# A change to a kernel

A Trainium2 kernel in raw Bass for eight cores. Each change is traced through the code before it is run; then its result is given, and at the end why.

## The inputs

From the reference program:

~~~python
kernel_name = 'mk_seq_postln_d1_jaxref_1024_821260'
def setup_inputs(seed: int = 0):
    np.random.seed(seed)
    _w = jnp.asarray
    def _L0_attn_setup():
        import jax, jax.numpy as jnp
        import numpy as np
        from math import sqrt
        DIM, RANK, NHEADS = (1024, 64, 16)
        B, T = (2, 2048)
        key = jax.random.key(seed)
        kx, kq, kk, kv = jax.random.split(key, 4)
        QK_a = sqrt(6.0 / (RANK + DIM))
        VO_a = sqrt(6.0 / (NHEADS * DIM + DIM))
        x = jax.random.normal(kx, (B, T, DIM), dtype=jnp.float32)
        Q = jax.random.uniform(kq, (NHEADS, RANK, DIM), jnp.float32, -QK_a, QK_a)
        K = jax.random.uniform(kk, (NHEADS, RANK, DIM), jnp.float32, -QK_a, QK_a)
        VO = jax.random.uniform(kv, (NHEADS, DIM, DIM), jnp.float32, -VO_a, VO_a)
        return {'x': x, 'Q': Q, 'K': K, 'VO': VO}
    _L0_attn_in = _L0_attn_setup()
    def _L0_ffn_setup():
        import jax, jax.numpy as jnp
        import numpy as np
        D_MODEL, D_FF, RANK = (1024, 4096, 256)
        B, S = (4, 4096)
        key = jax.random.key(seed)
        ks = jax.random.split(key, 7)
        return {'x': jax.random.normal(ks[0], (B, S, D_MODEL), dtype=jnp.float32), 'U1': jax.random.normal(ks[1], (D_MODEL, RANK), dtype=jnp.float32) * 0.02, 'V1': jax.random.normal(ks[2], (RANK, D_FF), dtype=jnp.float32) * 0.02, 'b1': jnp.zeros((D_FF,), dtype=jnp.float32), 'U2': jax.random.normal(ks[3], (D_FF, RANK), dtype=jnp.float32) * 0.02, 'V2': jax.random.normal(ks[4], (RANK, D_MODEL), dtype=jnp.float32) * 0.02, 'b2': jnp.zeros((D_MODEL,), dtype=jnp.float32)}
    _L0_ffn_in = _L0_ffn_setup()
    _d = {
        "L0_attn_x": _L0_attn_in["x"],
        "L0_attn_Q": _L0_attn_in["Q"],
        "L0_attn_K": _L0_attn_in["K"],
        "L0_attn_VO": _L0_attn_in["VO"],
        "L0_ffn_U1": _L0_ffn_in["U1"],
        "L0_ffn_V1": _L0_ffn_in["V1"],
        "L0_ffn_b1": _L0_ffn_in["b1"],
        "L0_ffn_U2": _L0_ffn_in["U2"],
        "L0_ffn_V2": _L0_ffn_in["V2"],
        "L0_ffn_b2": _L0_ffn_in["b2"],
    }
    _x0 = _d["L0_attn_x"]
    _d["L0_attn_x"] = jax.random.normal(jax.random.fold_in(jax.random.key(seed), 1), (4, 4096, 1024), dtype=_x0.dtype)
    del _x0
    return _d
~~~

## The kernel

This version passes the check below. Parts that the changes do not touch are left out, as marked.

~~~python
import contextlib
import numpy as np
import concourse.bass as bass
import concourse.mybir as mybir
from concourse.bass_utils import run_bass_kernel_spmd
F32 = mybir.dt.float32
BF = mybir.dt.bfloat16
ACT = mybir.ActivationFunctionType
ALU = mybir.AluOpType
D = 1024
T = 4096
TQ = 2048
NH = 16
R = 64
NB = 4
TB = 512
NTT = TB // 128
NUC = T // 128
NDC = D // 128
DFF = 4096
RK = 256
NFT = DFF // 128
EPS = 1e-5
# ... lines 24 to 30 stand in the diff
    x = nc.dram_tensor("x", [T, D], F32, kind="ExternalInput").ap()
    q_in = nc.dram_tensor("q", [NH, R, D], F32, kind="ExternalInput").ap()
    k_in = nc.dram_tensor("k", [NH, R, D], F32, kind="ExternalInput").ap()
    vo_in = nc.dram_tensor("vo", [NH, D, D], F32, kind="ExternalInput").ap()
    u1_in = nc.dram_tensor("u1", [D, RK], F32, kind="ExternalInput").ap()
    v1_in = nc.dram_tensor("v1", [RK, DFF], F32, kind="ExternalInput").ap()
    b1_in = nc.dram_tensor("b1", [DFF], F32, kind="ExternalInput").ap()
    u2_in = nc.dram_tensor("u2", [DFF, RK], F32, kind="ExternalInput").ap()
    v2_in = nc.dram_tensor("v2", [RK, D], F32, kind="ExternalInput").ap()
# ... lines 40 to 82 stand in the diff
        s_idn = sem("s_idn")
        s_kld = [sem(f"s_kld{i}") for i in range(4)]
        s_qld = [sem(f"s_qld{i}") for i in range(4)]
        s_xld = [sem(f"s_xld{i}") for i in range(8)]
        s_tp = sem("s_tp")
        s_tpe = sem("s_tpe")
# ... lines 89 to 94 stand in the diff
        s_nM = sem("s_nM")
        s_f = sem("s_f")
        s_ex = sem("s_ex")
# ... lines 98 to 104 stand in the diff
        s_vol = [sem("s_vol0"), sem("s_vol1")]
        s_vog = sem("s_vog")
        s_voe = sem("s_voe")
        s_xa = [sem(f"s_xa{tt}") for tt in range(NTT)]
# ... lines 109 to 111 left out
        s_eps1 = sem("s_eps1")
        s_rs1 = sem("s_rs1")
        s_h1 = sem("s_h1")
# ... lines 115 to 124 stand in the diff
        s_pve = sem("s_pve")
        s_hm = sem("s_hm")
        s_gl = sem("s_gl")
# ... lines 128 to 135 left out
        s_nmr = sem("s_nmr")
        s_o3 = sem("s_o3")
        s_y = [sem(f"s_y{b}") for b in range(NB)]
# ... lines 139 to 145 stand in the diff
            vo_sb = vo_t.ap()
            pT = [sb("pT0", [128, NDC * TB], BF), sb("pT1", [128, NDC * TB], BF)]
            att = sb("att", [128, NTT * D], F32)
            nm = [sb("nm0", [128, NST], F32), sb("nm1", [128, NST], F32)]
            nM = sb("nM", [128, NST], F32)
            f0 = sb("f0", [128, NST], F32)
            z = [sb("z0", [128, NST], F32), sb("z1", [128, NST], F32)]
            Z = sb("Z", [128, NST], F32)
            rz = sb("rz", [128, NST], F32)
            h1b = sb("h1b", [128, D], BF)
            b1sb = sb("b1sb", [128, NFT], F32)
            bst = sb("bst", [128, 24], F32)
            mv = sb("mv", [128, 8], F32)
# ... lines 159 to 172 stand in the diff
            NHC = 6
            Hc = [x_tok.ap()[:, 22528 + 512 * i:22528 + 512 * (i + 1)] for i in range(NHC)]
            p1 = [x_tok.ap()[:, 25600 + 1024 * i:25600 + 1024 * (i + 1)] for i in range(2)]
            q2 = [x_tok.ap()[:, 27648 + 1024 * i:27648 + 1024 * (i + 1)] for i in range(2)]
            def vo_step(m, s):
                return (0, 1, 0, 1, 2, 3, 2, 3)[s], (0, 0, 1, 1, 1, 1, 0, 0)[s] ^ (m % 2)
            idn = sb("idn", [128, 128], BF)
            wst = [ET[0].ap()[:, 0:8192], ET[0].ap()[:, 8192:16384]]
            xT = [ET[1].ap()[:, i * 4096:(i + 1) * 4096] for i in range(4)]
            xT.append(att.ap()[:, 0:2048].bitcast(BF))
            slot = [att.ap()[:, 2048 + 256 * i:2048 + 256 * (i + 1)].bitcast(BF)
                    for i in range(NSL)]
            def wT(kind, pr):
                if kind == "K":
                    return vo_sb[:, pr * D:(pr + 1) * D]
                return pT[pr // 4].ap()[:, (pr % 4) * D:(pr % 4 + 1) * D]
            def res(b, tt):
                if b == 3:
                    return att.ap()[:, tt * D:(tt + 1) * D]
# ... lines 192 to 199 stand in the diff
            pv = [stH.enter_context(nc.psum_tensor(f"pv{i}", [128, 512], F32))
                  for i in range(2)]
            pst = [ps_sc.ap()[:, i * 512:(i + 1) * 512].bitcast(BF) for i in range(4)]
# ... lines 203 to 212 stand in the diff
                a = att.ap()[:, tt * D:(tt + 1) * D]
                e.tensor_scalar(a, a, mv.ap()[:, 2 * tt:2 * tt + 1], rstd.ap()[:, tt:tt + 1],
                                ALU.subtract, ALU.mult).then_inc(s_h1, 1)
                e.wait_ge(s_h1, k + 1)
                if b < NB - 1:
                    if k >= 1:
                        e.wait_ge(s_hbst, 16 * k)
                    e.tensor_copy(h1b.ap()[:, :], a).then_inc(s_h1b, 1)
                else:
                    e.wait_ge(s_attg, 8 * NM)
                    e.tensor_copy(h1b3[:, tt * D:(tt + 1) * D], a).then_inc(s_h1b, 1)
            def tensor_a(e):
                def burst(q):
                    hd, tt, half = q // 8, (q % 8) // 2, q % 2
                    if q % 8 == 0:
                        e.wait_ge(s_hld[hd % 2], 64 * (hd // 2 + 1))
                    if q >= 1:
                        e.wait_ge(s_ex, q)
                    else:
                        e.wait_ge(s_tpe, len(tile_no))
                    for c in range(2):
                        for hf in range(2):
                            r0 = 64 * hf
                            mm = e.matmul(
                                ps_sc.ap()[:, hf * 1024 + c * 512:hf * 1024 + c * 512 + 512],
                                xqh[hd % 2].ap()[r0:r0 + 64, tt * 128:(tt + 1) * 128],
                                xkh[hd % 2].ap()[r0:r0 + 64,
                                                 half * 1024 + c * 512:
                                                 half * 1024 + c * 512 + 512],
                                start=True, stop=True)
                            if c == 1:
                                mm.then_inc(s_sc, 1)
# ... lines 245 to 262 stand in the diff
                    tt, eh = vo_step(m, s)
                    w = vo_sb if m < NM - 1 else vo_last
                    if s == 0:
                        e.wait_ge(s_pTe, 8 * (m + 1))
                    if s in (0, 2):
                        if m < NM - 1:
# ... lines 269 to 273 left out
                    for dc in range(NDC):
                        v0 = (eh * NDC + dc) * 512
                        mm = e.matmul(pv[vi % 2].ap()[:, 0:512],
                                      pT[m % 2].ap()[:, dc * 512 + tt * 128:
                                                     dc * 512 + (tt + 1) * 128],
                                      w[:, v0:v0 + 512],
                                      start=(dc == 0), stop=(dc == NDC - 1))
                        if dc == NDC - 1:
                            mm.then_inc(s_vog, 1)
                def transpose_tile(t):
                    n, kind, i = tile_no[t], t[0], t[1]
# ... lines 285 to 287 left out
                    else:
                        e.wait_ge((s_kld if kind == "k" else s_qld)[i // 2], 16)
                        src, col = wst[0 if kind == "k" else 1], i * D
                    if n >= 4:
                        e.wait_ge(s_tpe, n - 3)
                    for dc in range(NDC):
                        tp = e.transpose(pst[n % 4][:, dc * 128:(dc + 1) * 128],
                                         src[:, col + dc * 128:col + (dc + 1) * 128],
                                         idn.ap()[:, :])
                        if dc == NDC - 1:
                            tp.then_inc(s_tp, 1)
                def project(t):
                    n, (kind, i, pr) = proj_no[t], t
                    e.wait_ge(s_tpe, max(tile_no["x", 4 * i + 3], tile_no[kind.lower(), pr]) + 1)
                    if n >= 4:
                        e.wait_ge(s_pje, n - 3)
                    for dc in range(NDC):
                        mm = e.matmul(pp[n % 4].ap()[:, 0:512],
                                      wT(kind, pr)[:, dc * 128:(dc + 1) * 128],
                                      xT[i % NXT][:, dc * 512:(dc + 1) * 512],
# ... lines 308 to 313 stand in the diff
                        transpose_tile(t)
                    elif t[0] == "B":
                        burst(t[1])
                    else:
                        project(t)
                for m in range(NM + 1):
                    for s in range(8):
                        if m < NM:
# ... lines 322 to 327 stand in the diff
                tensor_ffn(e)
            def tensor_ffn(e):
                def bank(n):
                    if n >= 2:
                        e.wait_ge(s_pve, n - 1)
                    else:
                        e.wait_ge(s_voe, 8 * NM - 1 + n)
# ... lines 335 to 341 stand in the diff
                        mm = e.matmul(o, U1sb.ap()[:, dc * RK + rt * 128:dc * RK + rt * 128 + 128],
                                      hT[b][:, dc * 512:(dc + 1) * 512],
                                      start=(dc == 0), stop=(dc == NDC - 1))
                        if dc == NDC - 1:
                            mm.then_inc(s_pvg, 1)
                def v1(F):
                    b, ft = F // NFT, F % NFT
                    if ft == 0:
                        e.wait_ge(s_pve, pv_no("u1", b, 1) + 1)
                        e.wait_ge(s_w[1], 16)
                    if ft == 16:
                        e.wait_ge(s_w[2], 16)
# ... lines 354 to 360 stand in the diff
                        mm = e.matmul(ps_sc.ap()[:, (F % 4) * 512:(F % 4) * 512 + 512],
                                      w[:, c:c + 128], p1[b % 2][:, rc * 512:(rc + 1) * 512],
                                      start=(rc == 0), stop=(rc == 1))
                        if rc == 1:
                            mm.then_inc(s_hm, 1)
                def u2(F):
# ... lines 367 to 388 stand in the diff
                                      V2sb.ap()[:, r2 * D + dh * 512:r2 * D + dh * 512 + 512],
# ... lines 390 to 395 stand in the diff
                    v1(F)
                for F in range(NB * NFT):
                    b, ft = F // NFT, F % NFT
                    if F + 3 < NB * NFT:
                        v1(F + 3)
# ... lines 401 to 406 stand in the diff
                    v2(NB - 1, i)
            def scalar_a(e):
                for t, n in tile_no.items():
                    kind, i = t
                    e.wait_ge(s_tp, n + 1)
                    if kind != "x":
                        e.copy(wT(kind.upper(), i), pst[n % 4]).then_inc(s_tpe, 1)
                    else:
                        c, j = i // 4, i % 4
                        if j == 0 and c >= NXT:
                            e.wait_ge(s_pj, last_use(c - NXT) + 1)
                        e.copy(xT[c % NXT].rearrange("p (dc t) -> p dc t", dc=NDC)[
# ... lines 419 to 429 stand in the diff
                        e.wait_ge(s_nM, n + 1)
# ... lines 431 to 438 stand in the diff
                        if m >= NH and 0 <= turn < 8:
                            b, tt = m // NH - 1, turn // 2
                            rows = slice(b * 512 + tt * 128, b * 512 + (tt + 1) * 128)
                            if turn % 2 == 0:
                                e.wait_ge(s_h1b, 4 * b + tt + 1)
                                e.dma_start(h1_d[rows, :], att.ap()[:, tt * D:(tt + 1) * D]
                                            ).then_inc(s_h1st, 16)
                                e.dma_start(hb_d[rows, :], h1b.ap()[:, :]
                                            ).then_inc(s_hbst, 16)
                            else:
                                e.wait_ge(s_h1st, 16 * (4 * b + tt + 1))
# ... lines 450 to 455 stand in the diff
                    ft = F % NFT
                    e.wait_ge(s_hm, F + 1)
                    if F >= NHC:
                        e.wait_ge(s_u2, 2 * (F - NHC + 1))
                    e.activation(Hc[F % NHC], ps_sc.ap()[:, (F % 4) * 512:(F % 4) * 512 + 512],
                                 ACT.Gelu_apprx_tanh, bias=b1sb.ap()[:, ft:ft + 1]
                                 ).then_inc(s_gl, 1)
                for tt in range(NTT):
                    e.wait_ge(s_nmr, tt + 1)
                    r = res(NB - 1, tt)
                    e.activation(r, r, ACT.Identity, bias=nmr.ap()[:, tt:tt + 1],
                                 scale=rstd.ap()[:, tt:tt + 1]).then_inc(s_o3, 1)
            def vector_a(e):
                def ln1_stats(b, s):
# ... lines 470 to 472 left out
                    e.bn_stats(bst.ap()[:, b0 + 6 * eh:b0 + 6 * eh + 6],
                               att.ap()[:, tt * D + eh * 512:tt * D + eh * 512 + 512]
# ... lines 475 to 481 left out
                def norm(n):
                    e.wait_ge(s_ex, 2 * n + 2)
                    e.scalar_tensor_tensor(st(Z, n), st(z[0], n), st(f0, n), st(z[1], n),
# ... lines 485 to 490 stand in the diff
                    e.tensor_reduce(st(nm[half], n), ps_sc.ap()[:, :],
                                    axis=mybir.AxisListType.X, op=ALU.max, negate=True
                                    ).then_inc(s_mx, 1)
# ... lines 494 to 513 stand in the diff
                    else:
                        e.tensor_copy(slot[n % NSL], pp[n % 4].ap()[:, 0:512]
                                      ).then_inc(s_pje, 1)
                for t in order:
                    if t[0] in "KQ":
                        projected(t)
                    elif t[0] == "B":
                        burst(t[1])
                for m in range(NM + 1):
                    for s in range(8):
                        if m < NM:
                            gi = 8 * m + s
                            e.wait_ge(s_attg, gi + 1)
                            if m >= 2 and s == 0:
                                e.wait_ge(s_vog, 8 * (m - 1))
                            e.tensor_copy(pT[m % 2].ap()[:, s * 512:(s + 1) * 512],
                                          pa[gi % 2].ap()[:, 0:512]).then_inc(s_pTe, 1)
                        if m >= 1:
# ... lines 532 to 537 left out
                            e.wait_ge(s_vog, vi + 1)
# ... lines 539 to 556 left out
            def vector_ffn(e):
                def u1_evict(b):
                    if b >= 2:
                        e.wait_ge(s_hm, NFT * (b - 1))
                    for rt in range(2):
                        n = pv_no("u1", b, rt)
                        e.wait_ge(s_pvg, n + 1)
                        e.tensor_copy(p1[b % 2][:, rt * 512:(rt + 1) * 512],
                                      pv[n % 2].ap()[:, 0:512]).then_inc(s_pve, 1)
                def q2_evict(b):
                    e.wait_ge(s_u2, 2 * NFT * (b + 1))
                    if b >= 2:
                        e.wait_ge(s_pvg, pv_no("v2", b - 2, 7) + 1)
                    for r2 in range(2):
                        e.tensor_copy(q2[b % 2][:, r2 * 512:(r2 + 1) * 512],
                                      pa[r2].ap()[:, 0:512]).then_inc(s_q2e, 1)
# ... lines 573 to 578 left out
                def v2_evict(b):
                    e.wait_ge(s_hres, 4 * (b + 1))
                    for i in range(8):
# ... lines 582 to 585 left out
                        e.wait_ge(s_pvg, n + 1)
                        e.tensor_tensor(r, pv[n % 2].ap()[:, 0:512], r, ALU.add
                                        ).then_inc(s_pve, 1)
                        e.wait_ge(s_pve, n + 1)
                        b0 = 12 * (tt % 2)
                        e.bn_stats(bst.ap()[:, b0 + 6 * dh:b0 + 6 * dh + 6], r).then_inc(s_bn2, 1)
                        if dh == 1:
# ... lines 593 to 595 left out
                            if tt >= 1 and b < NB - 1:
                                norm2(b, tt - 1)
                    if b < NB - 1:
                        norm2(b, 3)
                u1_evict(0)
                for tt in range(NTT):
                    ln1_normalise(e, NB - 1, tt)
                for b in range(NB):
                    if b >= 1:
# ... lines 605 to 610 stand in the diff
                v2_evict(NB - 1)
            def sync_a(e):
                def load_head(hd):
                    b, h = hd // NH, hd % NH
                    pr, hh = h // 2, h % 2
                    if hd >= 2:
# ... lines 617 to 627 stand in the diff
                                    ).then_inc(s_hld[hd % 2], 16)
# ... lines 629 to 634 stand in the diff
                    for tt in range(NTT):
# ... lines 636 to 668 stand in the diff
                                ).then_inc(s_hrl[b % 2], 16)
# ... lines 670 to 681 stand in the diff
                            e.wait_ge(s_o, 4 * b + tt + 1)
                        else:
# ... lines 684 to 689 left out
                for b in range(NB):
                    e.wait_ge(s_y[b], 64)
            def gpsimd_a(e):
# ... lines 693 to 715 left out
                def add_b2(b):
                    if b < NB - 1:
                        e.wait_ge(s_hrl[b % 2], 16 * (b // 2 + 1))
                    for tt in range(NTT):
                        if b == NB - 1:
                            e.wait_ge(s_h1b, 4 * b + tt + 1)
# ... lines 722 to 728 left out
                def load_w(k, src_t, i, done):
                    e.dma_start(wst[k][:, i * 2 * D:(i + 1) * 2 * D].rearrange(
                        "p (pr d) -> p pr d", pr=2),
                        src_t.rearrange("h r d -> (h r) d")[i * 256:(i + 1) * 256, :].rearrange(
                            "(pr p) d -> p pr d", p=128)).then_inc(done[i], 16)
                load_x(0)
                e.memset(idn.ap()[:, :], 1.0).then_inc(s_one, 1)
                e.wait_ge(s_one, 1)
                e.affine_select(idn.ap()[:, :], idn.ap()[:, :], [[1, 128]], ALU.is_equal, 0.0,
# ... lines 738 to 742 left out
                    load_w(1, q_in, i, s_qld)
                for i in range(2, 8):
# ... lines 745 to 760 stand in the diff
                    e.dma_start(
                        w[:, eh * 4096:(eh + 1) * 4096].rearrange("p (dc e) -> p dc e", dc=NDC),
                        vo_in[m % NH, :, eh * 512:(eh + 1) * 512].rearrange(
                            "(dc p) e -> p dc e", p=128)).then_inc(done[eh], 16)
                load_vo(0, 0, vo_sb, s_vod)
                load_vo(0, 1, vo_sb, s_vod)
                for m in range(1, NM - 1):
# ... lines 768 to 772 left out
                    e.wait_ge(s_vog, 8 * (m - 1) + 6)
                    load_vo(m, m % 2, vo_sb, s_vod)
                    if ln:
                        root1(b, 2)
                    e.wait_ge(s_vog, 8 * (m - 1) + 8)
                    load_vo(m, 1 - m % 2, vo_sb, s_vod)
                    if ln:
                        root1(b, 3)
                e.wait_ge(s_sc, 2 * NQ)
# ... lines 782 to 792 stand in the diff
                load_vo(NM - 1, 0, vo_last, s_vol)
                e.dma_start(V1a.rearrange("p (rc f) -> p rc f", rc=2),
                            v1_in[:, 0:2048].rearrange("(rc p) f -> p rc f", p=128)
                            ).then_inc(s_w[1], 16)
                e.wait_ge(s_attg, 8 * NM)
                e.dma_start(V1b.rearrange("p (rc f) -> p rc f", rc=2),
                            v1_in[:, 2048:4096].rearrange("(rc p) f -> p rc f", p=128)
                            ).then_inc(s_w[2], 16)
                e.dma_start(b2row, b2_in.rearrange("(o d) -> o d", o=1).to_broadcast([128, D])
                            ).then_inc(s_b2, 16)
                for tt in range(NTT):
                    root1(NB - 1, tt)
# ... lines 805 to 807 left out
                for tt in range(NTT):
# ... lines 809 to 822 left out
def kernel(L0_attn_x, L0_attn_Q, L0_attn_K, L0_attn_VO,
           L0_ffn_U1, L0_ffn_V1, L0_ffn_b1, L0_ffn_U2, L0_ffn_V2, L0_ffn_b2):
    xs = np.ascontiguousarray(np.asarray(L0_attn_x, dtype=np.float32))
    Q = np.ascontiguousarray(np.asarray(L0_attn_Q, dtype=np.float32))
    K = np.ascontiguousarray(np.asarray(L0_attn_K, dtype=np.float32))
# ... lines 828 to 852 left out
~~~

## The check

Each version is built for the chip and then run in the instruction-level simulator with its race detector on. The run must end, and the outputs must be finite and agree with the reference within bounds. A version can fail by a data race, a semaphore race, a deadlock, NaN or inf, wrong values, a read of memory that it has not written, or a refusal by the build. The simulator fills memory that was never written with NaN and refuses most reads of bytes that still belong to an earlier tile. The race detector takes semaphore waits and drains, with what follows from them, as order. Queue order serves between TensorE's matmuls and transposes, except in the row-tile case below; on another engine it does not order a compute instruction's write after an earlier compute instruction's read, whatever the distance. It also counts as data races, when nothing orders them, two engines on one PSUM bank and 32-partition quadrant, reads included; two matmuls from different row tiles of one tiling mode into one bank and quadrant; and two Pool instructions in which different Q7 cores both read or both write the same 16 partitions, the cores being counted from each operand's start partition. A wait on an engine's compute instruction covers its earlier compute instructions. Most reads of SBUF or PSUM bytes last written under another tensor's name are refused, padding included.

## Change 1, to the kernel above

~~~diff
--- before.py
+++ after.py
@@ -24,7 +24,9 @@
 QK_SCALE = 1.0 / 32.0
 NM = NB * NH
 NQ = 8 * NM
-LEAD = 11
+LEAD = 10
+NSH = 4
+NSD = 4
 NST = 16
 def build_nc():
     nc = bass.Bass("TRN2", target_bir_lowering=False)
@@ -40,43 +42,62 @@
     b2_in = nc.dram_tensor("b2", [D], F32, kind="ExternalInput").ap()
     xk_d = nc.dram_tensor("xk_d", [NH // 2, 2, 128, T // 2], BF, kind="Internal").ap()
     xq_d = nc.dram_tensor("xq_d", [NH // 2, 128, TQ], BF, kind="Internal").ap()
+    et_d = nc.dram_tensor("et_d", [2, NSD, 128, T // 2], BF, kind="Internal").ap()
     h1_d = nc.dram_tensor("h1_d", [TQ, D], F32, kind="Internal").ap()
     hb_d = nc.dram_tensor("hb_d", [TQ, D], BF, kind="Internal").ap()
     y = nc.dram_tensor("y", [TQ, D], F32, kind="ExternalOutput").ap()
     sem = nc.alloc_semaphore
     with contextlib.ExitStack() as stA:
         x_tok = stA.enter_context(nc.sbuf_tensor("x_tok", [128, NUC * D], BF))
-        order = []
-        order += [("x", j) for j in range(4)]
+        order = [("x", j) for j in range(4)] + [("k", 0), ("k", 1)]
         for pr in range(8):
-            order += [("k", pr), ("K", 0, pr)]
+            order += [("K", 0, pr)]
+            order += [("k", pr + 2)] if pr < 6 else []
         order += [("x", 4 + j) for j in range(4)]
-        order += [("K", 1, pr) for pr in range(8)]
         for pr in range(8):
-            order += [("q", pr), ("Q", 0, pr), ("Q", 1, pr)]
-        order += [("x", 8 + j) for j in range(4)]
+            order += [("K", 1, pr)]
+            order += [("q", (pr - 1) // 2)] if pr in (1, 3, 5) else []
         for pr in range(8):
-            order += [("K", 2, pr), ("Q", 2, pr)]
-            if pr >= 4:
-                order += [("x", 8 + pr)]
-        for i in range(3, 8):
-            order += [("K", i, 0)]
-            if i < 7:
-                order += [("x", 4 * (i + 1) + j) for j in range(4)]
-        n_early = len(order)
-        order += [("K", i, pr) for pr in range(1, 8) for i in range(3, 8)]
-        order += [("Q", 3, pr) for pr in range(8)]
+            order += [("Q", 0, pr), ("Q", 1, pr)]
+            order += [("q", pr + 3)] if pr < 5 else []
+            order += [("x", 8 + pr - 4)] if pr >= 4 else []
+        for pr in range(8):
+            order += [("K", 2, pr), ("x", 12 + pr), ("Q", 2, pr)]
+        rest = [("K", i, pr) for pr in range(1, 8) for i in range(3, 8)]
+        rest += [("Q", 3, pr) for pr in range(8)]
+        fill = [("K", 3, 0), ("K", 4, 0)] + rest[:2]
+        order += [fill[0], ("x", 20), ("x", 21), fill[1], ("x", 22), ("x", 23),
+                  fill[2], ("x", 24), ("x", 25), ("K", 5, 0), ("x", 26), ("x", 27),
+                  fill[3], ("x", 28), ("x", 29), ("K", 6, 0), ("x", 30), ("x", 31)]
+        rest = rest[2:]
+        order += [rest[0], rest[5], ("K", 7, 0)]
+        rest = rest[1:5] + rest[6:]
+        n_early = len([t for t in order if t[0] in "KQ"])
         late = []
-        for j, t in enumerate(order[n_early:]):
-            if j >= 6 and (j - 6) % 3 == 0 and (j - 6) // 3 < LEAD:
-                late.append(("B", (j - 6) // 3))
+        for j, t in enumerate(rest):
+            if j >= 5 and (j - 5) % 3 == 0 and (j - 5) // 3 < LEAD:
+                late.append(("B", (j - 5) // 3))
             late.append(t)
-        order = order[:n_early] + late
+        order = order + late
         tile_no = {t: n for n, t in enumerate(t for t in order if t[0] in "kqx")}
         proj_no = {t: n for n, t in enumerate(t for t in order if t[0] in "KQ")}
         NPJ = len(proj_no)
         NSL = 8
         NXT = 5
+        def stored(e, n):
+            if n < n_early:
+                e.wait_ge(s_sl[n % NSL], 16 * (n // NSL + 1))
+            else:
+                first = n_early + (n % NSL - n_early) % NSL
+                e.wait_ge(s_sw[n % NSL], 16 * ((n - first) // NSL + 1))
+        def store(e, t):
+            n, (kind, i, pr) = proj_no[t], t
+            e.wait_ge(s_pje, n + 1)
+            if kind == "K":
+                dst = xk_d[pr, i // 4, :, (i % 4) * 512:(i % 4 + 1) * 512]
+            else:
+                dst = xq_d[pr, :, i * 512:(i + 1) * 512]
+            return dst
         def last_use(i):
             return max(n for t, n in proj_no.items() if t[1] == i)
         s_one = sem("s_one")
@@ -89,6 +110,7 @@
         s_pj = sem("s_pj")
         s_pje = sem("s_pje")
         s_sl = [sem(f"s_sl{i}") for i in range(NSL)]
+        s_sw = [sem(f"s_sw{i}") for i in range(NSL)]
         s_hld = [sem("s_hld0"), sem("s_hld1")]
         s_sc = sem("s_sc")
         s_mx = sem("s_mx")
@@ -98,7 +120,12 @@
         s_rs = sem("s_rs")
         s_Z = sem("s_Z")
         s_rz = sem("s_rz")
-        s_tr = [sem("s_tr0"), sem("s_tr1")]
+        s_tb = [sem("s_tb0"), sem("s_tb1")]
+        s_ts = [sem("s_ts0"), sem("s_ts1")]
+        s_sh = [sem("s_sh0"), sem("s_sh1")]
+        s_hrw = [sem(f"s_hrw{b}") for b in range(3)]
+        s_htp = sem("s_htp")
+        s_hte = sem("s_hte")
         s_attg = sem("s_attg")
         s_pTe = sem("s_pTe")
         s_vod = [sem("s_vod0"), sem("s_vod1")]
@@ -115,10 +142,10 @@
         s_h1b = sem("s_h1b")
         s_h1st = sem("s_h1st")
         s_hbst = sem("s_hbst")
-        s_w = [sem(n) for n in ("s_wU1", "s_wV1a", "s_wV1b", "s_wU2a", "s_wU2b", "s_wV2")]
+        s_w = [sem(n) for n in ("s_wU1", "s_wV1a", "s_wV1b", "s_wU2a", "s_wU2b", "s_wU2c",
+                                 "s_wU2d", "s_wV2")]
         s_b1 = sem("s_b1")
         s_b2 = sem("s_b2")
-        s_hT = [sem(f"s_hT{b}") for b in range(NB)]
         s_hrl = [sem("s_hrl0"), sem("s_hrl1")]
         s_hres = sem("s_hres")
         s_pvg = sem("s_pvg")
@@ -139,7 +166,8 @@
         with contextlib.ExitStack() as stH:
             sb = lambda name, shape, dt: stH.enter_context(nc.sbuf_tensor(name, shape, dt))
             ET = [sb("ET0", [128, NUC * TB], BF), sb("ET1", [128, NUC * TB], BF)]
-            Es = [sb("Es0", [128, T], BF), sb("Es1", [128, T], BF)]
+            Es = [sb("Es0", [128, T // 2], BF), sb("Es1", [128, T // 2], BF)]
+            Et = [sb("Et0", [128, T // 2], BF), sb("Et1", [128, T // 2], BF)]
             xkh = [sb("xkh0", [128, T // 2], BF), sb("xkh1", [128, T // 2], BF)]
             xqh = [sb("xqh0", [128, TB], BF), sb("xqh1", [128, TB], BF)]
             vo_t = sb("vo_sb", [128, 2 * NDC * 512], BF)
@@ -159,14 +187,16 @@
             rstd = sb("rstd", [128, 4], F32)
             negh = sb("negh", [128, 1], F32)
             nmr = sb("nmr", [128, 4], F32)
-            U2sb = [Es[0], Es[1]]
+            U2sb = [Es[0], Es[1], Et[0], Et[1]]
             U1sb, V2sb = xkh[0], xkh[1]
             vo_last = ET[0].ap()[:, 0:8192]
             hT = [ET[0].ap()[:, 8192:12288], ET[1].ap()[:, 0:4096],
                   ET[1].ap()[:, 4096:8192], ET[1].ap()[:, 8192:12288]]
             V1a = ET[0].ap()[:, 12288:16384]
             V1b = x_tok.ap()[:, 0:4096]
-            h1b3 = ET[1].ap()[:, 12288:16384]
+            h1row = [vo_sb[:, 0:4096], vo_sb[:, 4096:8192], pT[0].ap()[:, :],
+                     ET[1].ap()[:, 12288:16384]]
+            h1b3 = h1row[3]
             hres = [x_tok.ap()[:, 4096:4096 + 8192].bitcast(F32),
                     x_tok.ap()[:, 12288:12288 + 8192].bitcast(F32)]
             b2row = x_tok.ap()[:, 20480:20480 + 2048].bitcast(F32)
@@ -192,8 +222,10 @@
                 return hres[b % 2][:, tt * D:(tt + 1) * D]
             def pv_no(kind, b, i):
                 if kind == "u1":
-                    return (0, 2, 4, 14)[b] + i
-                return (6, 16, 24, 32)[b] + i
+                    return (0, 2, 8, 18)[b] + i
+                if kind == "t3":
+                    return 4 + i
+                return (10, 20, 28, 36)[b] + i
             ps_sc = stH.enter_context(nc.psum_tensor("ps_sc", [128, 2048], F32))
             pa = [stH.enter_context(nc.psum_tensor(f"pa{i}", [128, 512], F32))
                   for i in range(2)]
@@ -203,10 +235,14 @@
             pp = [pa[0], pa[1], pv[0], pv[1]]
             def st(t, n):
                 return t.ap()[:, n % NST:n % NST + 1]
-            def es_half(n, half):
-                return Es[n % 2].ap().rearrange("p (hf u) -> p hf u", hf=2)[
-                    :, :, half * 1024:(half + 1) * 1024]
-            sc_view = ps_sc.ap().rearrange("p (hf u) -> p hf u", hf=2)
+            def tiles_of(w):
+                return w.rearrange("p (dc t) -> p dc t", dc=NDC)
+            def key_chunk(JJ):
+                half, J = JJ // 16, JJ % 16
+                return 16 * (J // 8) + 8 * half + J % 8
+            def et_chunk(hd, JJ):
+                return ET[hd % 2].ap().rearrange("p (ti J q) -> p ti J q", J=NUC, q=32)[
+                    :, :, JJ, :]
             def ln1_normalise(e, b, tt):
                 k = 4 * b + tt
                 e.wait_ge(s_rs1, k + 1)
@@ -245,18 +281,19 @@
                 def att_group(m, s):
                     gi = 8 * m + s
                     if s == 0:
-                        e.wait_ge(s_tr[0], 32 * (2 * m + 2))
-                        e.wait_ge(s_tr[1], 32 * (2 * m + 2))
+                        e.wait_ge(s_sh[0], NSH * 16 * 4 * (m + 1))
+                        e.wait_ge(s_sh[1], NSH * 16 * 4 * (m + 1))
                     if gi >= 2:
                         e.wait_ge(s_pTe, gi - 1)
                     else:
                         e.wait_ge(s_pje, NPJ)
-                    for uc in range(NUC):
-                        mm = e.matmul(pa[gi % 2].ap()[:, 0:512],
-                                      x_tok.ap()[:, uc * D + s * 128:uc * D + (s + 1) * 128],
-                                      ET[m % 2].ap()[:, uc * 512:(uc + 1) * 512],
-                                      start=(uc == 0), stop=(uc == NUC - 1))
-                        if uc == NUC - 1:
+                    for JJ in range(NUC):
+                        x0 = key_chunk(JJ) * D + s * 128
+                        mm = e.matmul(pa[gi % 2].ap()[:, 0:512].rearrange(
+                                          "p (ti q) -> p ti q", q=32),
+                                      x_tok.ap()[:, x0:x0 + 128], et_chunk(m, JJ),
+                                      start=(JJ == 0), stop=(JJ == NUC - 1))
+                        if JJ == NUC - 1:
                             mm.then_inc(s_attg, 1)
                 def vo_group(m, s):
                     vi = 8 * m + s
@@ -308,6 +345,20 @@
                                       start=(dc == 0), stop=(dc == NDC - 1))
                         if dc == NDC - 1:
                             mm.then_inc(s_pj, 1)
+                def h1_tile(k):
+                    b, tt = k // 4, k % 4
+                    if tt == 0:
+                        e.wait_ge(s_hrw[b], 16)
+                    if k >= 4:
+                        e.wait_ge(s_hte, k - 3)
+                    else:
+                        e.wait_ge(s_ex, NQ)
+                    for dc in range(NDC):
+                        tp = e.transpose(pst[k % 4][:, dc * 128:(dc + 1) * 128],
+                                         h1row[b][:, tt * D + dc * 128:tt * D + dc * 128 + 128],
+                                         idn.ap()[:, :])
+                        if dc == NDC - 1:
+                            tp.then_inc(s_htp, 1)
                 e.wait_ge(s_idn, 1)
                 for t in order:
                     if t[0] in "kqx":
@@ -322,6 +373,9 @@
                             att_group(m, s)
                         if m >= 1:
                             vo_group(m - 1, s)
+                        if m == NM and s >= 3:
+                            for k in range(2 * (s - 3), 12 if s == 7 else 2 * (s - 2)):
+                                h1_tile(k)
                         q = 8 * m + s + LEAD
                         if q < NQ:
                             burst(q)
@@ -335,7 +389,10 @@
                     return pv[n % 2].ap()[:, 0:512]
                 def u1(b, rt):
                     if rt == 0:
-                        e.wait_ge(s_hT[b], 64 if b == 3 else 16)
+                        if b < 3:
+                            e.wait_ge(s_hte, 4 * b + 4)
+                        else:
+                            e.wait_ge(s_pve, pv_no("t3", 3, 3) + 1)
                         e.wait_ge(s_w[0], 16)
                     o = bank(pv_no("u1", b, rt))
                     for dc in range(NDC):
@@ -354,7 +411,7 @@
                     if F >= 4:
                         e.wait_ge(s_gl, F - 3)
                     else:
-                        e.wait_ge(s_ex, NQ)
+                        e.wait_ge(s_hte, 12)
                     w = V1a if ft < 16 else V1b
                     for rc in range(2):
                         c = rc * 2048 + (ft % 16) * 128
@@ -367,22 +424,22 @@
                     b, ft = F // NFT, F % NFT
                     if ft == 0:
                         if b == 0:
-                            e.wait_ge(s_w[3], 16)
-                            e.wait_ge(s_w[4], 16)
+                            for k in range(4):
+                                e.wait_ge(s_w[3 + k], 16)
                             e.wait_ge(s_pTe, 8 * NM)
                         else:
                             e.wait_ge(s_q2e, 2 * b)
                     e.wait_ge(s_gl, F + 1)
                     for r2 in range(2):
-                        c = (ft % 16) * RK + r2 * 128
-                        e.matmul(pa[r2].ap()[:, 0:512], U2sb[ft // 16].ap()[:, c:c + 128],
+                        c = (ft % 8) * RK + r2 * 128
+                        e.matmul(pa[r2].ap()[:, 0:512], U2sb[ft // 8].ap()[:, c:c + 128],
                                  Hc[F % NHC], start=(ft == 0), stop=(ft == NFT - 1)
                                  ).then_inc(s_u2, 1)
                 def v2(b, i):
                     tt, dh = i // 2, i % 2
                     if i == 0:
                         e.wait_ge(s_q2e, 2 * (b + 1))
-                        e.wait_ge(s_w[5], 16)
+                        e.wait_ge(s_w[7], 16)
                     o = bank(pv_no("v2", b, i))
                     for r2 in range(2):
                         mm = e.matmul(o, q2[b % 2][:, r2 * 512 + tt * 128:r2 * 512 + tt * 128 + 128],
@@ -390,6 +447,16 @@
                                       start=(r2 == 0), stop=(r2 == 1))
                         if r2 == 1:
                             mm.then_inc(s_pvg, 1)
+                def h1_tile3(tt):
+                    n = pv_no("t3", 3, tt)
+                    e.wait_ge(s_h1b, 4 * (NB - 1) + tt + 1)
+                    o = bank(n).bitcast(BF)
+                    for dc in range(NDC):
+                        tp = e.transpose(o[:, dc * 128:(dc + 1) * 128],
+                                         h1b3[:, tt * D + dc * 128:tt * D + dc * 128 + 128],
+                                         idn.ap()[:, :])
+                        if dc == NDC - 1:
+                            tp.then_inc(s_pvg, 1)
                 u1(0, 0)
                 u1(0, 1)
                 for F in range(3):
@@ -401,6 +468,8 @@
                     u2(F)
                     if b < NB - 1 and ft in (4, 6):
                         u1(b + 1, (ft - 4) // 2)
+                    if b == 0 and ft in (20, 22, 24, 26):
+                        h1_tile3((ft - 20) // 2)
                     if b >= 1 and ft >= 10 and ft % 2 == 0 and ft < 26:
                         v2(b - 1, (ft - 10) // 2)
                 for i in range(8):
@@ -419,11 +488,16 @@
                                    :, :, j * 128:(j + 1) * 128],
                                pst[n % 4].rearrange("p (dc t) -> p dc t", dc=NDC)
                                ).then_inc(s_tpe, 1)
+                def store_blocks(n, half):
+                    e.wait_ge(s_tb[half], n + 1)
+                    if n >= NSD:
+                        e.wait_ge(s_sh[half], NSH * 16 * (n - NSD + 1))
+                    e.dma_start(et_d[half, n % NSD], Et[half].ap()[:, :]).then_inc(s_ts[half], 16)
                 for q in range(NQ):
                     n, half = q // 2, q % 2
+                    if n >= 1:
+                        e.wait_ge(s_tb[half], n)
                     if half == 0:
-                        if n >= 2:
-                            e.wait_ge(s_tr[n % 2], 32 * (n // 2))
                         e.wait_ge(s_mx, q + 1)
                         bias = st(nm[0], n)
                     else:
@@ -431,8 +505,14 @@
                         e.activation(st(f0, n), st(nm[0], n), ACT.Exp, bias=st(nM, n),
                                      scale=-1.0).then_inc(s_f, 1)
                         bias = st(nM, n)
-                    e.activation(es_half(n, half), sc_view, ACT.Exp, bias=bias,
+                    e.activation(Es[half].ap()[:, :], ps_sc.ap()[:, :], ACT.Exp, bias=bias,
                                  accum_out=st(z[half], n)).then_inc(s_ex, 1)
+                    if half == 1:
+                        store_blocks(n, 0)
+                    elif n >= 1:
+                        store_blocks(n - 1, 1)
+                    if q == NQ - 1:
+                        store_blocks(n, 1)
                     if q >= LEAD:
                         m, s = (q - LEAD) // 8, (q - LEAD) % 8
                         turn = 8 * (m % NH) + s - 3
@@ -450,6 +530,10 @@
                                 nxt = slice((b + 1) * 512 + tt * 128, (b + 1) * 512 + (tt + 1) * 128)
                                 e.dma_start(att.ap()[:, tt * D:(tt + 1) * D], x[nxt, :]
                                             ).then_inc(s_xa[tt], 16)
+                for k in range(12):
+                    e.wait_ge(s_htp, k + 1)
+                    e.copy(tiles_of(hT[k // 4])[:, :, (k % 4) * 128:(k % 4 + 1) * 128],
+                           tiles_of(pst[k % 4])).then_inc(s_hte, 1)
                 e.wait_ge(s_b1, 16)
                 e.wait_ge(s_attg, 8 * NM)
                 for F in range(NB * NFT):
@@ -485,6 +569,13 @@
                                            ALU.mult, ALU.add).then_inc(s_Z, 1)
                     e.wait_ge(s_Z, n + 1)
                     e.reciprocal(st(rz, n), st(Z, n)).then_inc(s_rz, 1)
+                def transpose_half(n, half):
+                    if n >= 1:
+                        e.wait_ge(s_ts[half], 16 * n)
+                    e.transpose(
+                        Et[half].ap().rearrange("p (j J q) -> p j J q", j=4, q=32),
+                        Es[half].ap().rearrange("p (J j k) -> p j J k", j=4, k=32)
+                    ).then_inc(s_tb[half], 1)
                 def burst(q):
                     n, half = q // 2, q % 2
                     e.wait_ge(s_sc, 2 * (q + 1))
@@ -494,20 +585,24 @@
                     if half == 0:
                         if n >= 1:
                             norm(n - 1)
+                            transpose_half(n - 1, 1)
                     else:
                         e.wait_ge(s_mx, q + 1)
                         e.tensor_tensor(st(nM, n), st(nm[0], n), st(nm[1], n), ALU.min
                                         ).then_inc(s_nM, 1)
                         e.wait_ge(s_f, n + 1)
-                        e.tensor_scalar(es_half(n, 0), es_half(n, 0), st(f0, n), None,
+                        e.tensor_scalar(Es[0].ap()[:, :], Es[0].ap()[:, :], st(f0, n), None,
                                         ALU.mult).then_inc(s_rs, 1)
+                        e.wait_ge(s_rs, n + 1)
+                        transpose_half(n, 0)
                         if q == NQ - 1:
                             norm(n)
+                            transpose_half(n, 1)
                 def projected(t):
                     n = proj_no[t]
                     e.wait_ge(s_pj, n + 1)
                     if n >= NSL:
-                        e.wait_ge(s_sl[n % NSL], 16 * (n // NSL))
+                        stored(e, n - NSL)
                     if t[0] == "K":
                         e.tensor_scalar_mul(slot[n % NSL], pp[n % 4].ap()[:, 0:512], QK_SCALE
                                             ).then_inc(s_pje, 1)
@@ -605,6 +700,13 @@
                         q2_evict(b - 1)
                     if b < NB - 1:
                         u1_evict(b + 1)
+                    if b == 0:
+                        for tt in range(NTT):
+                            n = pv_no("t3", 3, tt)
+                            e.wait_ge(s_pvg, n + 1)
+                            e.tensor_copy(tiles_of(hT[3])[:, :, tt * 128:(tt + 1) * 128],
+                                          tiles_of(pv[n % 2].ap()[:, 0:512].bitcast(BF))
+                                          ).then_inc(s_pve, 1)
                     if b >= 1:
                         v2_evict(b - 1)
                 q2_evict(NB - 1)
@@ -617,11 +719,10 @@
                         e.wait_ge(s_sc, 16 * (hd - 1))
                     if hd == 0:
                         for t in [("K", i, 0) for i in range(8)] + [("Q", 0, 0)]:
-                            n = proj_no[t]
-                            e.wait_ge(s_sl[n % NSL], 16 * (n // NSL + 1))
+                            stored(e, proj_no[t])
                     if hd == 2:
-                        for k in range(NSL):
-                            e.wait_ge(s_sl[k], 16 * NPJ // NSL)
+                        for n in range(NPJ - NSL, NPJ):
+                            stored(e, n)
                     for hf in range(2):
                         e.dma_start(xkh[hd % 2].ap()[hf * 64:hf * 64 + 64, :],
                                     xk_d[pr, hf, hh * 64:hh * 64 + 64, :]
@@ -629,6 +730,9 @@
                         e.dma_start(xqh[hd % 2].ap()[hf * 64:hf * 64 + 64, :],
                                     xq_d[pr, hh * 64:hh * 64 + 64, b * 512:(b + 1) * 512]
                                     ).then_inc(s_hld[hd % 2], 16)
+                for t, n in proj_no.items():
+                    if n < n_early:
+                        e.dma_start(store(e, t), slot[n % NSL]).then_inc(s_sl[n % NSL], 16)
                 load_head(0)
                 load_head(1)
                 for hd in range(NM):
@@ -636,33 +740,34 @@
                         n = 4 * hd + tt
                         if tt == 0 and hd >= 2:
                             e.wait_ge(s_attg, 8 * (hd - 1))
-                        e.wait_ge(s_rs, n + 1)
-                        e.wait_ge(s_ex, 2 * n + 2)
                         if n == 0:
                             e.wait_ge(s_tp, max(tile_no.values()) + 1)
                         if n == 4:
                             e.wait_ge(s_pj, NPJ)
-                        for hf in range(2):
-                            e.dma_start_transpose(
-                                ET[hd % 2].ap().rearrange("p (uc t) -> p uc t", uc=NUC)[
-                                    :, hf * 16:(hf + 1) * 16, tt * 128:(tt + 1) * 128],
-                                Es[n % 2].ap()[:, hf * 2048:(hf + 1) * 2048]
-                            ).then_inc(s_tr[n % 2], 16)
+                        for half in range(2):
+                            e.wait_ge(s_ts[half], 16 * (n + 1))
+                            rows = et_d[half, n % NSD].rearrange("(i k) (j f) -> j k i f", i=4, j=4)
+                            for j in range(4):
+                                e.dma_start(
+                                    ET[hd % 2].ap()[32 * j:32 * (j + 1), :].rearrange(
+                                        "p (ti h f) -> p ti h f", ti=16, h=2)[
+                                        :, 4 * tt:4 * tt + 4, half, :],
+                                    rows[j]).then_inc(s_sh[half], 16)
+                        if n == 4:
+                            load_head(2)
                     if hd == 1:
                         for tt in range(NTT):
                             e.dma_start(att.ap()[:, tt * D:(tt + 1) * D],
                                         x[tt * 128:(tt + 1) * 128, :]).then_inc(s_xa[tt], 16)
-                    if hd + 2 < NM:
+                    if 0 < hd < NM - 2:
                         load_head(hd + 2)
-                e.wait_ge(s_attg, 8 * (NM - 1))
-                def load_hT(b):
+                e.wait_ge(s_vog, 8 * (NM - 1))
+                for b in range(NB - 1):
                     e.wait_ge(s_hbst, 64 * (b + 1))
-                    e.dma_start_transpose(hT[b].rearrange("p (dc t) -> p dc t", dc=NDC),
-                                          hb_d[b * 512:(b + 1) * 512, :]).then_inc(s_hT[b], 16)
-                load_hT(0)
+                    e.dma_start(h1row[b].rearrange("p (tt d) -> p tt d", tt=NTT),
+                                hb_d[b * 512:(b + 1) * 512, :].rearrange("(tt p) d -> p tt d", p=128)
+                                ).then_inc(s_hrw[b], 16)
                 e.wait_ge(s_attg, 8 * NM)
-                load_hT(1)
-                load_hT(2)
                 def load_res(b):
                     e.dma_start(hres[b % 2].rearrange("p (tt d) -> p tt d", tt=NTT),
                                 h1_d[b * 512:(b + 1) * 512, :].rearrange("(tt p) d -> p tt d", p=128)
@@ -670,12 +775,6 @@
                 e.wait_ge(s_h1st, 64 * (NB - 1))
                 load_res(0)
                 load_res(1)
-                for tt in range(NTT):
-                    e.wait_ge(s_h1b, 4 * (NB - 1) + tt + 1)
-                    e.dma_start_transpose(
-                        hT[3].rearrange("p (dc t) -> p dc t", dc=NDC)[
-                            :, :, tt * 128:(tt + 1) * 128],
-                        h1b3[:, tt * D:(tt + 1) * D]).then_inc(s_hT[3], 16)
                 for b in range(NB):
                     for tt in range(NTT):
                         if b < NB - 1:
@@ -745,16 +844,11 @@
                     load_x(i)
                 e.memset(negh.ap()[:, :], -0.5).then_inc(s_cst, 1)
                 e.wait_ge(s_cst, 1)
-                for (kind, i, pr), n in proj_no.items():
-                    e.wait_ge(s_pje, n + 1)
-                    if kind == "K":
-                        dst = xk_d[pr, i // 4, :, (i % 4) * 512:(i % 4 + 1) * 512]
-                    else:
-                        dst = xq_d[pr, :, i * 512:(i + 1) * 512]
-                    e.dma_start(dst, slot[n % NSL]).then_inc(s_sl[n % NSL], 16)
-                for k in range(NSL):
-                    e.wait_ge(s_sl[k], 16 * NPJ // NSL)
+                for t, n in proj_no.items():
+                    if n >= n_early:
+                        e.dma_start(store(e, t), slot[n % NSL]).then_inc(s_sw[n % NSL], 16)
                 e.wait_ge(s_pj, NPJ)
+                e.wait_ge(s_attg, 3)
                 e.dma_start(b1sb.ap(), b1_in.rearrange("(ft p) -> p ft", p=128),
                             allow_slow_non_contiguous=True).then_inc(s_b1, 16)
                 def load_vo(m, eh, w, done):
@@ -782,11 +876,14 @@
                 e.dma_start(U1sb.ap().rearrange("p (dc r) -> p dc r", dc=NDC),
                             u1_in.rearrange("(dc p) r -> p dc r", p=128)).then_inc(s_w[0], 16)
                 e.dma_start(V2sb.ap().rearrange("p (rc d) -> p rc d", rc=2),
-                            v2_in.rearrange("(rc p) d -> p rc d", p=128)).then_inc(s_w[5], 16)
-                for k in range(2):
-                    e.wait_ge(s_tr[k], 32 * 2 * NM)
-                    e.dma_start(U2sb[k].ap().rearrange("p (fc r) -> p fc r", fc=16),
-                                u2_in[k * 2048:(k + 1) * 2048, :].rearrange(
+                            v2_in.rearrange("(rc p) d -> p rc d", p=128)).then_inc(s_w[7], 16)
+                for k in range(4):
+                    if k < 2:
+                        e.wait_ge(s_tb[k], 4 * NM)
+                    else:
+                        e.wait_ge(s_ts[k - 2], 16 * 4 * NM)
+                    e.dma_start(U2sb[k].ap().rearrange("p (fc r) -> p fc r", fc=8),
+                                u2_in[k * 1024:(k + 1) * 1024, :].rearrange(
                                     "(fc p) r -> p fc r", p=128)).then_inc(s_w[3 + k], 16)
                 e.wait_ge(s_attg, 8 * (NM - 1))
                 load_vo(NM - 1, 1, vo_last, s_vol)
~~~

### Trace

1. Hunks in order.
- Constants: `LEAD` 10, `NSH = NSD = 4`.
- DRAM ring `et_d`; new `order`; helpers `stored` and `store`.
- Semaphores `s_sw`, `s_tb`, `s_ts`, `s_sh`, `s_hrw`, `s_htp`, `s_hte`; `s_tr` and `s_hT` go; `s_w` grows to 8.
- `Es` is halved and `Et` added; U2 splits four ways; `h1row` added; `pv_no` renumbered for "t3".
- `key_chunk` and `et_chunk` feed `att_group`.
- TensorE: `h1_tile`, `h1_tile3`. ScalarE: `store_blocks`, hT copies. VectorE: `transpose_half`, t3 evictions.
- Sync: early stores, shuffle DMAs, h1 row loads. Pool: late stores, an `s_attg` wait, U2 loads.

2. Is the projection order complete? K and Q need 64 + 32 = 96 entries. Before `rest` come 16 K for chunks 0 and 1, 16 Q, 16 for chunk 2, 6 in the fill block, then K5/1, K5/2 and K7/0. That makes `n_early` = 57. `rest` has 43 entries, less 2 and 2, leaving 39; 57 + 39 = 96. K5/0 follows x 23, K6/0 follows x 27, K7/0 follows x 31. Chunk 5 overwrites xT[0] after Q0/7, and chunks 6 and 7 overwrite chunks 1 and 2 after their Q uses. The order is sound.

3. Do slot counts agree? `stored` counts sync stores in `s_sl` and Pool stores in `s_sw`. For n = 57, n%8 = 1 and `first` = 57, so the wait is 16. For n = 65 it is 32. A slot's next store follows VectorE's wait for the former one, so these counts are exact.

4. Does the new transpose carry the right values? Input column J*128 + 32j + k of query 32i+q goes to Et partition 32i+k, column 512j + 32J + q. `rows[j]` is [32, 4, 512], and the target is partitions 32j to 32j+31, ti = 4tt+i, one half of 512 columns. So ET partition 32j+k holds key offset 32j+k, and `et_chunk` picks JJ = 16*half + J with 16×32 queries. Es column J*128 is hf*1024 + u, hence the key chunk is 16*(J//8) + 8*half + J%8, as `key_chunk` returns. Values agree; partitions come from dim 0.

5. Are Es and Et guarded? ScalarE at q = 2n+half waits `s_tb[half]` ≥ n, so the previous block has been transposed. `transpose_half` waits `s_ts[half]` ≥ 16n, so the previous store has read Et. Half 0 follows the `s_rs` wait; half 1 follows `norm`, which waits `s_ex` ≥ 2n+2. At most one store per half is outstanding, so `s_ts` counts are exact.

6. Can that ring deadlock? At q = 8, ScalarE stores (3,1); bursts 0 to 9 are issued before `att_group(0,0)`, so 256 on each `s_sh` can arrive. Tile 4 half 1 is stored at q = 10, after `att_group(0,0)` begins, and its shuffle leads to `load_head(2)`, needed only by burst 16. In a middle trip, store n = 4hd+4 at q = 8hd+9 is issued at m = hd-1, s = 7; the shuffle it needs waits for head hd-2's attention, already issued. No cycle appears.

7. Are `s_sh` counts exact? Each tile and half issues four DMAs:
`rows[j]).then_inc(s_sh[half], 16)`, 64 per tile. Between tile n and n+1 on sync the only regular wait is `e.wait_ge(s_ts[half], 16 * (n + 1))`, which concerns the store, not an earlier shuffle. So with stores 0 to 3 landed, shuffles 0, 1, 2, 3 may all be in flight, up to 256 increments on one semaphore.

8. Follow the first reuse: `store_blocks(4, 0)` waits `s_sh[0]` ≥ 64, meaning tile 0's shuffle should have read `et_d[0, 0]`. Tiles 1 to 3 may already have added increments. Does queue order save it? The Trainium skill's page DMA: Bandwidth & Descriptors says that completion is not FIFO per issuing engine, and that two in-flight DMAs sharing a semaphore can meet a wait for the earlier before it has landed. Here each shuffle has 32 partitions over up to 16 engines, so one engine lagging on tile 0 can be covered by others running tile 1. The wait at 64 can be met by different increments.

9. The same at the reader: `att_group(0,0)` waits `NSH * 16 * 4 * (m + 1)` = 256 on each half. Tile 4's half 0 is stored at q = 9, inside the lead bursts, and its shuffle into ET[1] needs `s_tp`, `s_pj` and `s_ts`, none of which follows tile 3's shuffle. So its increments can fill the 256 while tile 3 is still writing ET[0]. The removed `s_tr[n % 2]` had an exact count, because Es[n%2] was refilled only after its transposes had finished; nothing replaces that chain. In a middle trip, head m+1 waits only `s_attg` ≥ 8m, which permits the same overlap.

10. FFN places. `h1row[0..1]` (vo_sb) and pT[0] are loaded after `s_vog` ≥ 504, beyond their last use at m = 62. `h1_tile` waits `s_hrw` and `s_ex` ≥ NQ, or `s_hte` for bank reuse. hT[1] and hT[2] are written after `s_htp`, which follows all attention matmuls on TensorE. Closed.

11. Bank numbering: u1 0–3, t3 4–7, u1 8–9, v2 10–17, u1 18–19, then 20 onwards. TensorE issue and VectorE eviction follow it. A bf16 view of a 512-word bank is 1024 columns, enough for eight 128-wide transposes. U2 loads wait for the last `s_tb` or `s_ts` of each buffer. These hold.

12. Weighing: values, space and progress look right. The fault is the shared `s_sh[half]`, first met at `att_group(0,0)` or `store_blocks(4, 0)`: several outstanding DMAs count on one semaphore, and intermediate thresholds do not identify which have landed. The data hazard on `et_d` is a consequence, so a semaphore race is the likeliest first report. The remaining doubt is whether the detector takes DMAs of one queue as ordered in completion. The forecast is failure by a semaphore race.

Verdict before the run: it fails with a semaphore race (chance of passing: 27 in 100).

### Result

The version failed with a semaphore race.

~~~text
SemaphoreRace: Activation (I-27199) waits for semaphore $152 s_sh0 >= 64, which can be met by SP (I-38795) (incremented it to 16), SP (I-38796) (incremented it to 32), SP (I-38797) (incremented it to 48), SP (I-38798) (incremented it to 64) and also by SP (I-38825) (incremented it to 208), SP (I-38826) (incremented it to 224), SP (I-38827) (incremented it to 240), SP (I-38828) (incremented it to 256): on hardware the wait may pass after either.
~~~

## Trying a fix

Step 8 names this fault. Activation's `s_sh0 >= 64` is `store_blocks(4, 0)`; SP I-38795 to I-38798 are tile 0's four shuffles, I-38825 to I-38828, at 208 to 256, tile 3's. A count per ring slot also cures step 9's wait.

~~~diff
--- before.py
+++ after.py
@@ -123,5 +123,5 @@
         s_tb = [sem("s_tb0"), sem("s_tb1")]
         s_ts = [sem("s_ts0"), sem("s_ts1")]
-        s_sh = [sem("s_sh0"), sem("s_sh1")]
+        s_sh = [[sem(f"s_sh{h}_{k}") for k in range(NSD)] for h in range(2)]
         s_hrw = [sem(f"s_hrw{b}") for b in range(3)]
         s_htp = sem("s_htp")
@@ -282,6 +282,7 @@
                     gi = 8 * m + s
                     if s == 0:
-                        e.wait_ge(s_sh[0], NSH * 16 * 4 * (m + 1))
-                        e.wait_ge(s_sh[1], NSH * 16 * 4 * (m + 1))
+                        for half in range(2):
+                            for k in range(NSD):
+                                e.wait_ge(s_sh[half][k], NSH * 16 * (m + 1))
                     if gi >= 2:
                         e.wait_ge(s_pTe, gi - 1)
@@ -492,5 +493,5 @@
                     e.wait_ge(s_tb[half], n + 1)
                     if n >= NSD:
-                        e.wait_ge(s_sh[half], NSH * 16 * (n - NSD + 1))
+                        e.wait_ge(s_sh[half][n % NSD], NSH * 16 * (n // NSD))
                     e.dma_start(et_d[half, n % NSD], Et[half].ap()[:, :]).then_inc(s_ts[half], 16)
                 for q in range(NQ):
@@ -753,5 +754,5 @@
                                         "p (ti h f) -> p ti h f", ti=16, h=2)[
                                         :, 4 * tt:4 * tt + 4, half, :],
-                                    rows[j]).then_inc(s_sh[half], 16)
+                                    rows[j]).then_inc(s_sh[half][n % NSD], 16)
                         if n == 4:
                             load_head(2)
~~~

Shuffle n + 4 follows store n + 4, which waits for all 64 increments of shuffle n on the same slot, so every count is exact; the four slots cover one head in `att_group`. Six more semaphores are needed. The main risk is a fault that the race hid: the two views in `transpose_half` differ in shape and are both contiguous, so the block order of `Et` rests on how the transpose walks them. A pass is somewhat likelier than not. Chance of passing: 62 in 100.

The patched version passed the check.

The run confirms that a semaphore per half and ring slot removes the reported race, and that the transpose's block order gives right values; the patched version was not run on a chip. The try misdescribes the two views in `transpose_half`: both have the shape [128, 4, 16, 32], and only the one of `Et` is contiguous. The one of `Es` steps 32 columns per j and 128 per J, so the views pair the blocks as step 4 says. The patch cures the fault: each wait's count can now be reached only when the four DMAs of the awaited tile, and those of the earlier tiles in its slot, have landed. Four tiles' shuffles may still be outstanding, so no overlap is given up, only six more semaphores taken. The `att_group` hunk was not tested alone.

## Why change 1 failed

The deciding rule is from the Trainium skill's page DMA: Bandwidth & Descriptors: DMAs in flight together on one semaphore can fill each other's count, and completion is not FIFO per issuing engine. Before the change `e.wait_ge(s_tr[n % 2], 32 * (n // 2))` held back each refill of `Es[n % 2]` until its two transposes had landed. A chip could be harmed: the store may overwrite `et_d` before tile 0's shuffle has read it.

The trace in hindsight. Steps 7 and 8 decided it, and both hold. Step 9's second site, the wait for 256 in `att_group`, rests on the same sharing; the patched version waits there for each slot's semaphore.

Step 12 leaves the first site open, "first met at `att_group(0,0)` or `store_blocks(4, 0)`"; the message names ScalarE's wait, which is `store_blocks(4, 0)`, and does not report the TensorE wait.

Step 12's doubt, whether the detector orders completions of one queue's DMAs, is settled for this wait: it does not take the increments of these shuffles as ordered. The passing run bears out the values of step 4 and found no fault in the FFN of steps 10 and 11, whose eviction lines are partly left out.

To carry over. Where several DMAs in flight add to one semaphore, check for each wait that every increment it does not count is ordered after the wait, or after the increments that it counts. A semaphore per ring slot gives this only if a slot's next DMAs are ordered after the slot's earlier ones have landed, as the wait in `store_blocks` does here.
